# A change to a kernel

A Trainium2 kernel in raw Bass. Each change is traced through the code before it is run; then its result is given, and at the end why.

## The kernel

This version passes the check below. Parts that the changes do not touch are left out, as marked.

~~~python
from contextlib import ExitStack
import concourse.bass as bass
from concourse import mybir
F32 = mybir.dt.float32
BF16 = mybir.dt.bfloat16
F16 = mybir.dt.float16
U32 = mybir.dt.uint32
ALU = mybir.AluOpType
ACT = mybir.ActivationFunctionType
AX = mybir.AxisListType
P = 128
NEG = -1.0e30
# ... lines 13 to 15 left out
def build(nc, x, ctx_in, w, u, Wa, Wp, w_std, w_rec, Wi, bi, Wf, bf, ln_scale, gate_w, w_gate, w_up,
          w_down, out, NB=None, NE=None):
    B, T, D = x.shape
    H = w_std.shape[0]
    R = 8
    DH = D // H
    DS = DH - R
    KC = D // P
    E = gate_w.shape[1]
# ... lines 25 to 28 left out
    nb, ne = NB or B, NE or E
# ... lines 30 to 35 left out
    WSC = 256.0
# ... lines 37 to 39 left out
    with ExitStack() as whole:
        def sem(name):
            return whole.enter_context(nc.semaphore(name))
        def sbw(name, shape, dt=F32):
            return whole.enter_context(nc.sbuf_tensor(name, shape, dt))
        ps = whole.enter_context(nc.psum_tensor("ps", [P, 8, 512], F32))
        counts = sbw("counts", [P, E], U32)
        with ExitStack() as ctx:
            def sb(name, shape, dt=F32):
                return ctx.enter_context(nc.sbuf_tensor(name, shape, dt))
# ... lines 50 to 58 left out
            eps5 = sb("eps5", [P, 1])
            eps6 = sb("eps6", [P, 1])
# ... lines 61 to 70 left out
            zc = sb("zc", [P, KC, T])
# ... lines 72 to 88 left out
            ex = sb("ex", [P, KC, T])
            vT = sb("vT", [P, KC, T])
            gg = sb("gg", [P, KC, T])
            cc = sb("cc", [P, KC, T])
            gv = sb("gv", [P, KC, T])
# ... lines 94 to 103 left out
            qs = sb("qs", [P, KC, T])
            ks = sb("ks", [P, KC, T])
            vs = sb("vs", [P, D])
# ... lines 107 to 124 left out
            Lt = sb("Lt", [P, T])
            Rt = sb("Rt", [P, 4, T])
# ... lines 127 to 133 stand in the diff
            fe = sb("fe", [H, T])
# ... lines 135 to 138 left out
            fm = sb("fm", [H, T])
            efm = sb("efm", [H, T])
            dm = sb("dm", [P, 4, 4, T])
# ... lines 142 to 148 stand in the diff
            hrs = sb("hrs", [P, H])
            hn = sb("hn", [P, H, DH])
# ... lines 151 to 155 left out
            er = sb("er", [P, E])
            top = sb("top", [P, 8])
            er2 = sb("er2", [P, E])
            sel = sb("sel", [P, E])
            selb = sb("selb", [P, E], BF16)
# ... lines 161 to 167 stand in the diff
            kept = sb("kept", [P, E])
            key = sb("key", [P, E])
            key2 = sb("key2", [P, E])
            key3 = sb("key3", [P, E])
# ... lines 172 to 175 left out
            wpair = sb("wpair", [P, 8])
            junk = sb("junk", [P, 8, E])
            pos = sb("pos", [P, E])
            pair = sb("pair", [P, 8, 2], U32)
# ... lines 180 to 182 left out
            x1_ready = sem("x1_ready")
# ... lines 184 to 188 left out
            act_step = sem("act_step")
            dve_step = sem("dve_step")
# ... lines 191 to 206 left out
            e_ready = sem("e_ready")
# ... lines 208 to 218 left out
            q_ps = sem("q_ps")
# ... lines 220 to 226 stand in the diff
            nmT_ready = sem("nmT_ready")
            st_ps = sem("st_ps")
            p_ready = sem("p_ready")
# ... lines 230 to 234 left out
            kT2_free = sem("kT2_free")
            kT2_ready = sem("kT2_ready")
# ... lines 237 to 242 left out
            fm_ready = sem("fm_ready")
# ... lines 244 to 246 left out
            spread_ready = sem("spread_ready")
            l_ps = sem("l_ps")
            d_ready = sem("d_ready")
            qk_ps = sem("qk_ps")
            cm_ready = sem("cm_ready")
            vc_ps = sem("vc_ps")
            vc_ready = sem("vc_ready")
# ... lines 254 to 258 left out
            hvar_ready = sem("hvar_ready")
            hrs_ready = sem("hrs_ready")
            hn_ready = sem("hn_ready")
            x3_ready = sem("x3_ready")
            x3_go = sem("x3_go")
# ... lines 264 to 280 left out
            masks_ready = sem("masks_ready")
            zeros_ready = sem("zeros_ready")
# ... lines 283 to 315 stand in the diff
            block = ctx.enter_context(nc.Block())
# ... lines 317 to 380 left out
            def _(pool):
# ... lines 382 to 456 left out
                pool.sem_inc(vT_free, 1)
# ... lines 458 to 468 stand in the diff
                    pool.wait_ge(ctx_used, 1)
                    pool.sem_inc(ctx_used, -1)
                    pool.tensor_tensor(cc[:, :, 1:T], cc[:, :, 1:T], sq_[:, :, 0:T - 1], ALU.add).then_inc(den_ready, 1)
                def hold_ctx():
                    pool.tensor_copy(vTk[:, :, :], vT[:, :, :]).then_inc(pool_step, 1)
# ... lines 474 to 483 left out
                def second_residual():
                    pool.wait_ge(hn_ready, 1)
                    pool.sem_inc(hn_ready, -1)
                    pool.tensor_tensor(hw[:, :], hn[:, :, :].rearrange("p h d -> p (h d)"), lnsc[:, :], ALU.mult).then_inc(pool_step, 1)
# ... lines 488 to 491 left out
                    pool.tensor_tensor(x3[:, :], x2[:, :], hw[:, :], ALU.add).then_inc(x3_ready, 1)
# ... lines 493 to 499 stand in the diff
                    pool.wait_ge(pool_step, 1)
                    pool.sem_inc(pool_step, -1)
                    pool.tensor_scalar(key3[:, :], key3[:, :], ROUND, None, ALU.add)
                    pool.tensor_tensor(kept[:, :], kept[:, :], sel[:, :], ALU.mult)
                    pool.tensor_tensor(key2[:, :], key2[:, :], slot1[:, :], ALU.add).then_inc(pool_step, 1)
                    pool.wait_ge(pool_step, 1)
                    pool.sem_inc(pool_step, -1)
                    pool.tensor_scalar(key3[:, :], key3[:, :], ROUND, 1.0 - P * COLS, ALU.subtract, ALU.mult).then_inc(pool_step, 1)
                    pool.wait_ge(pool_step, 1)
                    pool.sem_inc(pool_step, -1)
                    pool.tensor_tensor(key[:, :], key2[:, :], key3[:, :], ALU.add).then_inc(pool_step, 1)
                    pool.wait_ge(pool_step, 1)
                    pool.sem_inc(pool_step, -1)
                    pool.tensor_tensor(key2[:, :], key[:, :], kept[:, :], ALU.mult).then_inc(key_ready, 1)
                def make_pairs():
# ... lines 515 to 521 stand in the diff
                    pool.tensor_scalar(miss[:, :], miss[:, :], -1.0, None, ALU.add)
                    pool.tensor_scalar(tok_f[:, :], tok_f[:, :], float(T), None, ALU.add).then_inc(pool_step, 1)
                    pool.wait_ge(pool_step, 1)
                    pool.sem_inc(pool_step, -1)
                    pool.tensor_tensor(slotf[:, :], miss[:, :], keys[:, :], ALU.add).then_inc(pool_step, 1)
# ... lines 527 to 531 left out
                def store_pairs():
                    for k in range(8):
                        pool.indirect_dma_start(out=slot_d[:, :], out_offset=bass.IndirectOffsetOnAxis(ap=slots[:, k:k + 1], axis=0),
                                                in_=pair[:, k, :], in_offset=None).then_inc(pairs_stored, 16)
                pool.wait_ge(tabs_ready, 1)
                pool.sem_inc(tabs_ready, -1)
                pool.wait_ge(scratch_set, 80)
# ... lines 539 to 569 stand in the diff
                step(nb + 2, ahead=False, attn=False, mlstm=False)
                step(nb + 3, ahead=False, attn=False, mlstm=False, route=False)
                pairs_done(nb)
# ... lines 573 to 575 left out
            def _(act):
# ... lines 577 to 592 left out
                def rstd_of(n, eps):
# ... lines 594 to 599 left out
                def exp_k():
                    act.wait_ge(kT_ps, 1)
                    act.sem_inc(kT_ps, -1)
                    act.activation(ex[:, :, :].rearrange("p k t -> p (k t)"), ps[:, KT_BANK, :], ACT.Exp,
                                   bias=nshift[:, :]).then_inc(e_ready, 1)
                def vT_copy():
# ... lines 606 to 610 left out
                    act.activation(vT[:, :, :].rearrange("p k t -> p (k t)"), ps[:, CT_BANK, :], ACT.Copy).then_inc(vT_ready, 1)
                def xnT_copy():
                    act.wait_ge(xnT_ps, 1)
                    act.sem_inc(xnT_ps, -1)
                    act.activation(xnT[:, :, :].rearrange("p k t -> p (k t)"), ps[:, XN_BANK, :], ACT.Copy).then_inc(xnT_ready, 1)
# ... lines 616 to 630 stand in the diff
                    act.activation(nmT[:, :], ps[:, NM_BANK, 0:T], ACT.Copy).then_inc(nmT_ready, 1)
                def exps(r):
                    return act.activation(pT[:, r, :, :].rearrange("p c t -> p (c t)"), ps[:, S_BANK + r, :], ACT.Exp)
                def row_sum_inverse():
                    act.wait_ge(sum_ps, 1)
                    act.sem_inc(sum_ps, -1)
# ... lines 637 to 642 stand in the diff
                    act.sem_inc(qT_ps, -1)
                    act.activation(qT[:, :, :].rearrange("p k t -> p (k t)"), ps[:, QT_BANK, :], ACT.Copy).then_inc(qT_ready, 1)
                def log_gates():
                    act.wait_ge(g_ps, 1)
                    act.sem_inc(g_ps, -1)
                    act.activation(ig[:, :], ps[0:H, G_BANK, 0:T], ACT.Identity, bias=gbias[0:H, :])
                    act.activation(fg[:, :], ps[32:32 + H, G_BANK, 0:T], ACT.Identity, bias=gbias[32:32 + H, :]).then_inc(act_step, 1)
                    act.wait_ge(act_step, 1)
                    act.sem_inc(act_step, -1)
# ... lines 652 to 654 left out
                    act.activation(fe[:, :], fa[:, :], ACT.Exp, scale=-1.0).then_inc(act_step, 1)
                    act.wait_ge(act_step, 1)
                    act.sem_inc(act_step, -1)
                    act.activation(fl[:, :], fe[:, :], ACT.Ln, bias=1.0).then_inc(lf_parts, 1)
                def efm_part():
                    act.wait_ge(fm_ready, 1)
                    act.sem_inc(fm_ready, -1)
                    act.activation(efm[:, :], fm[:, :], ACT.Exp, scale=-1.0).then_inc(efm_ready, 1)
# ... lines 663 to 673 stand in the diff
                    act.wait_ge(vc_ps, 1)
                    act.sem_inc(vc_ps, -1)
                    act.activation(vc[:, :, 0:DH - 1], ps[:, VC_BANK, :].rearrange("p (h d) -> p h d", h=H)[:, :, 0:DH - 1],
                                   ACT.Copy).then_inc(vc_ready, 1)
                def hT_copy():
                    act.wait_ge(hT_ps, 1)
                    act.sem_inc(hT_ps, -1)
                    act.activation(hT[:, :, :].rearrange("p c t -> p (c t)"), ps[:, HT_BANK, :], ACT.Copy).then_inc(hT_ready, 1)
                def raw_heads():
                    return ps[:, HB_BANK:HB_BANK + 2, 0:8 * (DH + 1)].rearrange("p b (h e) -> p b h e", e=DH + 1)
# ... lines 684 to 690 stand in the diff
                       .then_inc(hsq_ready, 1)
# ... lines 692 to 698 stand in the diff
                def zT_copy(i):
                    act.wait_ge(zT_ps, 1)
                    act.sem_inc(zT_ps, -1)
                    act.activation(zT[:, :, :].rearrange("p k t -> p (k t)"), ps[:, ZT_BANK, :], ACT.Copy).then_inc(zT_ready, 1)
                    act.dma_start(z_d[bass.ds(i * P, P), :], zn[:, :]).then_inc(zn_stored, 16)
                def router_exp():
                    act.wait_ge(nmx_ready, 1)
                    act.sem_inc(nmx_ready, -1)
                    act.activation(er[:, :], ps[:, R_BANK, 0:E], ACT.Exp, bias=nmx[:, :]).then_inc(er_ready, 1)
                def x1_copy():
                    act.wait_ge(x1_go, 1)
# ... lines 710 to 771 stand in the diff
                step(0, attn=False, mlstm=False, route=False, pairs=False)
                step(1, mlstm=False, route=False, pairs=False)
                step(2, route=False, pairs=False)
                step(3, pairs=False)
                with act.Fori(4, nb) as j:
# ... lines 777 to 782 left out
            def _(pe):
# ... lines 784 to 789 left out
                def k_turn():
                    pe.wait_ge(kn_ready, 1)
                    pe.sem_inc(kn_ready, -1)
                    turn(KT_BANK, lambda c: kn[:, c * P:(c + 1) * P], kT_ps)
# ... lines 794 to 797 left out
                def y_turn():
                    pe.wait_ge(y_ready, 1)
                    pe.sem_inc(y_ready, -1)
                    turn(YT_BANK, lambda c: yy[:, c, :], yT_ps)
                def xn_turn():
                    pe.wait_ge(xn_ready, 1)
                    pe.sem_inc(xn_ready, -1)
                    turn(XN_BANK, lambda c: xn[:, c * P:(c + 1) * P], xnT_ps)
# ... lines 806 to 816 left out
                def v():
                    for k in range(KC):
                        m = pe.matmul(ps[:, V_BANK, :], xnT[:, k, :], wv[:, k, :], start=(k == 0), stop=(k == KC - 1))
                    m.then_inc(v_ps, 1)
# ... lines 821 to 837 left out
                def scores_turned():
                    masks(S_BANK, mask_st)
                    for c in range(4):
                        for r in range(4):
                            pe.matmul(ps[:, S_BANK + r, c * T:(c + 1) * T], ks[32 * r:32 * r + 32, c, :],
                                      qs[32 * r:32 * r + 32, c, :], start=False, stop=False, skip_group_check=True)
# ... lines 844 to 849 left out
                def row_sums():
                    for r in range(4):
                        m = pe.matmul(ps[32 * r:32 * r + 32, SUM_BANK, :], onesf[:, 0:DH],
                                      pT[:, r, :, :].rearrange("p c t -> p (c t)"), start=True, stop=True)
                    m.then_inc(sum_ps, 1)
                def weighted_v():
# ... lines 856 to 861 left out
                def project():
                    pe.wait_ge(oT_ready, 1)
                    pe.sem_inc(oT_ready, -1)
                    for k in range(KC):
                        m = pe.matmul(ps[:, PR_BANK, :], oT[:, k, :], wp[:, k, :], start=(k == 0), stop=(k == KC - 1))
                    m.then_inc(att_ps, 1)
# ... lines 868 to 881 left out
                def spread_gates():
                    pe.matmul(ps[:, LT_BANK, 0:T], sel_l[:, :], a17[:, :], start=True, stop=True).then_inc(lt_ps, 1)
# ... lines 884 to 896 left out
                def centre():
                    for c in range(4):
                        m = pe.matmul(ps[:, VC_BANK, c * P:(c + 1) * P], kT2[:, c, :], cmat[:, :], start=True, stop=True)
                    m.then_inc(vc_ps, 1)
                def head_sums():
                    for c in range(4):
                        for r in range(4):
                            m = pe.matmul(ps[32 * r:32 * r + 32, HT_BANK, c * T:(c + 1) * T], vc[:, 4 * c + r, :],
                                          cm[:, r, c, :], start=True, stop=True)
                    m.then_inc(hT_ps, 1)
                def max_back():
                    pe.wait_ge(efm_ready, 1)
                    pe.sem_inc(efm_ready, -1)
                    pe.transpose(ps[:, EN_BANK, EN_COL:EN_COL + H], efm[:, :], ident[0:H, 0:H])
# ... lines 911 to 918 left out
                def z_turn():
                    pe.wait_ge(zn_ready, 1)
                    pe.sem_inc(zn_ready, -1)
                    turn(ZT_BANK, lambda c: zn[:, c * P:(c + 1) * P], zT_ps)
                def router():
                    pe.wait_ge(zT_ready, 1)
                    pe.sem_inc(zT_ready, -1)
                    for k in range(KC):
                        m = pe.matmul(ps[:, R_BANK, 0:E], zT[:, k, :], gw[:, k, :], start=(k == 0), stop=(k == KC - 1))
                    m.then_inc(rl_ps, 1)
                def places():
                    pe.wait_ge(sel_ready, 1)
                    pe.sem_inc(sel_ready, -1)
                    pe.matmul(ps[:, R_BANK, 64:64 + E], ustrict[:, :], selb[:, :], start=True, stop=False)
# ... lines 933 to 960 stand in the diff
                        scores()
                    if mlstm:
# ... lines 963 to 1015 stand in the diff
                step(1, mlstm=False, route=False, pairs=False)
                step(2, route=False, pairs=False)
                step(3, pairs=False)
                with pe.Fori(4, nb) as j:
                    step(j)
# ... lines 1021 to 1028 left out
            def _(dve):
# ... lines 1030 to 1088 left out
                def past_weights():
                    dve.wait_ge(g_ready, 1)
                    dve.sem_inc(g_ready, -1)
                    dve.tensor_tensor_scan(flat(sq_), flat(dtab), flat(gg), 0.0, ALU.mult, ALU.add).then_inc(past_ready, 1)
# ... lines 1093 to 1098 stand in the diff
                    dve.tensor_tensor_scan(flat(sp_), flat(dtab), flat(gv), 0.0, ALU.mult, ALU.add).then_inc(dve_step, 1)
                    dve.wait_ge(dve_step, 1)
                    dve.sem_inc(dve_step, -1)
                def add_past_ctx():
                    dve.tensor_tensor(cv[:, :, 1:T], cv[:, :, 1:T], sp_[:, :, 0:T - 1], ALU.add).then_inc(dve_step, 1)
                    dve.wait_ge(dve_step, 1)
                    dve.sem_inc(dve_step, -1)
                def wkv_inverse():
                    dve.wait_ge(den_ready, 1)
                    dve.sem_inc(den_ready, -1)
                    dve.reciprocal(rden[:, :, :], cc[:, :, :]).then_inc(dve_step, 1)
                    dve.wait_ge(dve_step, 1)
                    dve.sem_inc(dve_step, -1)
                def wkv_ratio():
                    dve.tensor_tensor(yy[:, :, :], cv[:, :, :], rden[:, :, :], ALU.mult).then_inc(y_ready, 1)
                def first_residual():
                    dve.wait_ge(yT_ps, 1)
                    dve.sem_inc(yT_ps, -1)
# ... lines 1117 to 1123 stand in the diff
                def row_max():
                    dve.wait_ge(s_ps, 1)
                    dve.sem_inc(s_ps, -1)
                    dve.tensor_reduce(nm[:, :].rearrange("p (r j) -> p r j", r=4)[:, :, 0:4],
                                      ps[:, S_BANK:S_BANK + 4, :].rearrange("p r (c t) -> p r c t", c=4), AX.X, ALU.max,
                                      negate=True).then_inc(nm_ready, 1)
                def divide_by_row_sums():
                    dve.wait_ge(o_ps, 1)
                    dve.sem_inc(o_ps, -1)
# ... lines 1133 to 1139 stand in the diff
                    dve.wait_ge(dve_step, 1)
                    dve.sem_inc(dve_step, -1)
                def gate_sums():
# ... lines 1143 to 1153 left out
                    dve.tensor_tensor_scan(cmx[:, :], onesf[0:H, :], a17[0:H, :], -3.0e38, ALU.mult, ALU.max).then_inc(dve_step, 1)
                    dve.wait_ge(dve_step, 1)
                    dve.sem_inc(dve_step, -1)
                    dve.tensor_scalar(nx17[0:H, :], cmx[:, :], -1.0, None, ALU.mult).then_inc(m_ready, 1)
# ... lines 1158 to 1164 stand in the diff
                def wide(t, n):
                    return t[:, :].unsqueeze(2).to_broadcast([P, H, n])
                def normalizer():
                    dve.wait_ge(nabs_ready, 1)
                    dve.sem_inc(nabs_ready, -1)
# ... lines 1170 to 1176 stand in the diff
                    dve.wait_ge(hsq_ready, 1)
                    dve.sem_inc(hsq_ready, -1)
# ... lines 1179 to 1202 stand in the diff
                    dve.sem_inc(zn_stored, -16)
                    norm(3, x3[:, :], zn[:, :], zn_ready)
                def router_max():
                    dve.wait_ge(rl_ps, 1)
                    dve.sem_inc(rl_ps, -1)
                    dve.tensor_reduce(nmx[:, :], ps[:, R_BANK, 0:E], AX.X, ALU.max, negate=True).then_inc(nmx_ready, 1)
                def choose():
                    dve.wait_ge(er_ready, 1)
                    dve.sem_inc(er_ready, -1)
                    dve.max(top[:, :], er[:, :]).then_inc(dve_step, 1)
                    dve.wait_ge(dve_step, 1)
                    dve.sem_inc(dve_step, -1)
                    dve.match_replace(er2[:, :], top[:, :], er[:, :], -1.0).then_inc(dve_step, 1)
                    dve.wait_ge(dve_step, 1)
# ... lines 1217 to 1242 stand in the diff
                    dve.tensor_reduce(wpair[:, :], junk[:, :, :], AX.X, ALU.add).then_inc(keys_ready, 1)
                def step(j, ahead=True, attn=True, mlstm=True, route=True, pairs=True):
# ... lines 1245 to 1302 stand in the diff
                dve.wait_ge(scale_parts, 1)
# ... lines 1304 to 1369 left out
            def sb(name, shape, dt=F32):
                return ctx.enter_context(nc.sbuf_tensor(name, shape, dt))
# ... lines 1372 to 1781 left out
~~~

## The check

Each version is built for the chip and then run in the instruction-level simulator with its race detector on. The run must end, and the outputs must be finite and agree with the reference within bounds. A version can fail by a data race, a semaphore race, a deadlock, NaN or inf, wrong values, a read of memory that it has not written, or a refusal by the build. The simulator fills memory that was never written with NaN and refuses most reads of bytes that still belong to an earlier tile.

## Change 1, to the kernel above

~~~diff
--- before.py
+++ after.py
@@ -127,7 +127,6 @@
             hT = sb("hT", [P, 4, T])
             nabs = sb("nabs", [P, H])
             hvar2 = sb("hvar2", [P, H])
-            hsc = sb("hsc", [P, H])
             ig = sb("ig", [H, T])
             fg = sb("fg", [H, T])
             fa = sb("fa", [H, T])
@@ -142,7 +141,7 @@
             cm = sb("cm", [P, 4, 4, T])
             enT = sb("enT", [P, H])
             nrm = sb("nrm", [P, H])
-            rn = sb("rn", [P, H])
+            nrm2 = sb("nrm2", [P, H])
             hsq = sb("hsq", [P, H, DH])
             hvar = sb("hvar", [P, H])
             hlv = sb("hlv", [P, H])
@@ -161,7 +160,6 @@
             selacc = sb("selacc", [P, E], BF16)
             s8 = sb("s8", [P, 1])
             r8 = sb("r8", [P, 1])
-            wsel = sb("wsel", [P, E])
             slot1 = sb("slot1", [P, E])
             trash = sb("trash", [P, 1])
             tok_f = sb("tok_f", [P, 1])
@@ -220,7 +218,6 @@
             k_ps = sem("k_ps")
             v_ps = sem("v_ps")
             qk_ready = sem("qk_ready")
-            v_ready = sem("v_ready")
             s_ps = sem("s_ps")
             nm_ready = sem("nm_ready")
             nmT_ps = sem("nmT_ps")
@@ -283,33 +280,36 @@
             tab_parts = sem("tab_parts")
             scale_parts = sem("scale_parts")
             vT_free = sem("vT_free")
-            places_taken = sem("places_taken")
-            yT_free = sem("yT_free")
-            ld_free = sem("ld_free")
-            KT_BANK = 2
-            CT_BANK = 1
-            YT_BANK = 1
-            XN_BANK = 0
-            Q_BANK = 2
+            cc_ready = sem("cc_ready")
+            qk0_taken = sem("qk0_taken")
+            qk3_taken = sem("qk3_taken")
+            d0_taken = sem("d0_taken")
+            sum_free = sem("sum_free")
+            en_taken = sem("en_taken")
+            KT_BANK = 0
+            CT_BANK = 7
+            YT_BANK = 3
+            XN_BANK = 3
+            Q_BANK = 5
             K_BANK = 0
-            V_BANK = 6
-            S_BANK = 0
-            NM_BANK = 6
-            SUM_BANK = 7
+            V_BANK = 1
+            S_BANK = 4
+            NM_BANK = 2
+            SUM_BANK = 2
             O_BANK = 4
-            PR_BANK = 5
-            QT_BANK = 7
-            G_BANK = 4
-            RT_BANK = 4
-            LT_BANK = 5
+            PR_BANK = 4
+            QT_BANK = 3
+            G_BANK = 0
+            RT_BANK = 3
+            LT_BANK = 0
             LD_BANK = 4
             QK_BANK = 0
-            VC_BANK = 5
+            VC_BANK = 1
             HT_BANK = 2
-            EN_BANK = 3
-            HB_BANK = 6
-            ZT_BANK = 6
-            R_BANK = 7
+            EN_BANK = 5
+            HB_BANK = 2
+            ZT_BANK = 1
+            R_BANK = 6
             EN_COL = 0
             blank = pT[:, :, :, :].rearrange("p a b t -> p (a b t)")[:, 0:2 * SLOTS // P].bitcast(U32)
             wraw = dm[:, :, :, :].rearrange("p a b t -> p (a b t)")
@@ -458,11 +458,11 @@
                 pool.sem_inc(kT2_free, 1)
                 pool.sem_inc(const_ready, 3)
                 def weigh_gg():
+                    pool.wait_ge(e_ready, 1)
+                    pool.sem_inc(e_ready, -1)
                     pool.tensor_tensor(gg[:, :, :], gam[:, :, :], ex[:, :, :], ALU.mult).then_inc(g_ready, 1)
                 def weigh_cc():
-                    pool.wait_ge(e_ready, 1)
-                    pool.sem_inc(e_ready, -1)
-                    pool.tensor_tensor(cc[:, :, :], zc[:, :, :], ex[:, :, :], ALU.mult)
+                    pool.tensor_tensor(cc[:, :, :], zc[:, :, :], ex[:, :, :], ALU.mult).then_inc(cc_ready, 1)
                 def add_past_weights():
                     pool.wait_ge(past_ready, 1)
                     pool.sem_inc(past_ready, -1)
@@ -493,7 +493,6 @@
                 def make_keys():
                     pool.wait_ge(pos_ready, 1)
                     pool.sem_inc(pos_ready, -1)
-                    pool.tensor_scalar(wsel[:, :], er[:, :], r8[:, :], 1.0 / WSC, ALU.mult, ALU.mult)
                     pool.tensor_scalar(kept[:, :], pos[:, :], float(CAP), None, ALU.is_lt)
                     pool.tensor_scalar(key3[:, :], pos[:, :], 0.5 - P / 2, 1.0 / P, ALU.add, ALU.mult)
                     pool.tensor_scalar(key2[:, :], pos[:, :], float(COLS), None, ALU.mult).then_inc(pool_step, 1)
@@ -515,7 +514,7 @@
                     pool.wait_ge(keys_ready, 1)
                     pool.sem_inc(keys_ready, -1)
                     pool.tensor_scalar(miss[:, :], keys[:, :], 0.0, trash[:, :], ALU.is_equal, ALU.mult)
-                    pool.tensor_copy(pair[:, :, 1].bitcast(F32), wpair[:, :])
+                    pool.tensor_scalar(pair[:, :, 1].bitcast(F32), wpair[:, :], r8[:, :], 1.0 / WSC, ALU.mult, ALU.mult)
                     pool.tensor_copy(pair[:, :, 0], tok_f[:, :].to_broadcast([P, 8])).then_inc(pool_step, 1)
                     pool.wait_ge(pool_step, 1)
                     pool.sem_inc(pool_step, -1)
@@ -539,31 +538,31 @@
                 pool.sem_inc(scratch_set, -80)
                 def pairs_done(n):
                     pool.wait_ge(pairs_stored, n * (16 * 8))
-                def step(j, ahead=True, attn=True, mlstm=True, route=True, pairs=True):
-                    if ahead:
+                def step(j, ahead=True, attn=True, mlstm=True, route=True, pairs=True, again=True):
+                    if ahead:
+                        weigh_gg()
                         weigh_cc()
-                        weigh_gg()
+                    if pairs:
+                        make_keys()
                     if route:
                         second_residual()
                     if ahead:
                         add_past_weights()
                     if pairs:
+                        if again:
+                            pairs_done(j - 4)
+                        make_pairs()
                         store_pairs()
                     if attn:
                         spread_ctx()
-                    if route:
-                        make_keys()
-                    if pairs:
-                        pairs_done(j - 3)
-                    if route:
-                        make_pairs()
                     if ahead:
                         hold_ctx()
                 step(0, attn=False, mlstm=False, route=False, pairs=False)
                 step(1, mlstm=False, route=False, pairs=False)
                 step(2, route=False, pairs=False)
                 step(3, pairs=False)
-                with pool.Fori(4, nb) as j:
+                step(4, again=False)
+                with pool.Fori(5, nb) as j:
                     step(j)
                 step(nb, ahead=False)
                 step(nb + 1, ahead=False, attn=False)
@@ -616,15 +615,15 @@
                 def q_copy():
                     act.wait_ge(q_ps, 1)
                     act.sem_inc(q_ps, -1)
-                    act.activation(qs[:, :, :].rearrange("p k t -> p (k t)"), ps[:, Q_BANK, :], ACT.Copy).then_inc(qk_ready, 1)
+                    act.activation(qs[:, :, :].rearrange("p k t -> p (k t)"), ps[:, Q_BANK, :], ACT.Copy)
                 def k_copy():
                     act.wait_ge(k_ps, 1)
                     act.sem_inc(k_ps, -1)
-                    act.activation(ks[:, :, :].rearrange("p k t -> p (k t)"), ps[:, K_BANK, :], ACT.Copy)
+                    act.activation(ks[:, :, :].rearrange("p k t -> p (k t)"), ps[:, K_BANK, :], ACT.Copy).then_inc(qk_ready, 1)
                 def v_copy():
                     act.wait_ge(v_ps, 1)
                     act.sem_inc(v_ps, -1)
-                    act.activation(vs[:, :], ps[:, V_BANK, :], ACT.Copy).then_inc(v_ready, 1)
+                    act.activation(vs[:, :], ps[:, V_BANK, :], ACT.Copy)
                 def nmT_copy():
                     act.wait_ge(nmT_ps, 1)
                     act.sem_inc(nmT_ps, -1)
@@ -637,6 +636,7 @@
                     act.activation(lsum[:, :], ps[:, SUM_BANK, :], ACT.Ln).then_inc(act_step, 1)
                     act.wait_ge(act_step, 1)
                     act.sem_inc(act_step, -1)
+                    act.sem_inc(sum_free, 1)
                     act.activation(rinv[:, :], lsum[:, :], ACT.Exp, scale=-1.0).then_inc(rinv_ready, 1)
                 def qT_copy():
                     act.wait_ge(qT_ps, 1)
@@ -663,11 +663,11 @@
                 def rt_copy():
                     act.wait_ge(rt_ps, 1)
                     act.sem_inc(rt_ps, -1)
-                    act.activation(Rt[:, :, :].rearrange("p c t -> p (c t)"), ps[:, RT_BANK, :], ACT.Copy)
+                    act.activation(Rt[:, :, :].rearrange("p c t -> p (c t)"), ps[:, RT_BANK, :], ACT.Copy).then_inc(spread_ready, 1)
                 def lt_copy():
                     act.wait_ge(lt_ps, 1)
                     act.sem_inc(lt_ps, -1)
-                    act.activation(Lt[:, :], ps[:, LT_BANK, 0:T], ACT.Copy).then_inc(spread_ready, 1)
+                    act.activation(Lt[:, :], ps[:, LT_BANK, 0:T], ACT.Copy)
                 def exp_log_d(r):
                     return act.activation(dm[:, r, :, :].rearrange("p c t -> p (c t)"), ps[:, LD_BANK + r, :], ACT.Exp)
                 def centred_copy():
@@ -684,7 +684,7 @@
                 def head_squares():
                     act.wait_ge(raw_ps, 1)
                     act.sem_inc(raw_ps, -1)
-                    act.activation(enT[:, :], ps[:, EN_BANK, EN_COL:EN_COL + H], ACT.Identity, bias=eps6[:, :])
+                    act.activation(enT[:, :], ps[:, EN_BANK, EN_COL:EN_COL + H], ACT.Identity, bias=eps6[:, :]).then_inc(en_taken, 1)
                     act.activation(nabs[:, :].rearrange("p (b h) -> p b h", b=2), raw_heads()[:, :, :, DH], ACT.Abs)\
                        .then_inc(nabs_ready, 1)
                     act.activation(hsq[:, :, :].rearrange("p (b h) d -> p b h d", b=2), raw_heads()[:, :, :, 0:DH], ACT.Square)\
@@ -692,7 +692,7 @@
                 def head_rstd():
                     act.wait_ge(hvar_ready, 1)
                     act.sem_inc(hvar_ready, -1)
-                    act.activation(hlv[:, :], hvar2[:, :], ACT.Ln, scale=1.0 / DH, bias=eps6[:, :]).then_inc(act_step, 1)
+                    act.activation(hlv[:, :], hvar2[:, :], ACT.Ln).then_inc(act_step, 1)
                     act.wait_ge(act_step, 1)
                     act.sem_inc(act_step, -1)
                     act.activation(hrs[:, :], hlv[:, :], ACT.Exp, scale=-0.5).then_inc(hrs_ready, 1)
@@ -710,62 +710,55 @@
                     act.sem_inc(x1_go, -1)
                     act.activation(x1[:, :], x1n[:, :], ACT.Copy).then_inc(x1_ready, 1)
                 def step(j, ahead=True, attn=True, mlstm=True, route=True, pairs=True):
-                    if route:
-                        hT_copy()
-                    if mlstm:
-                        centred_copy()
                     if ahead:
                         rstd_of(0, eps5)
                     if route:
-                        head_squares()
+                        act.wait_ge(l_ps, 1)
+                        act.sem_inc(l_ps, -1)
+                        exp_log_d(0).then_inc(d0_taken, 1)
+                        for r in (2, 3, 1):
+                            exp_log_d(r).then_inc(d_ready, 1)
                     if ahead:
                         exp_k()
                     if attn:
                         xnT_copy()
+                    if pairs:
+                        router_exp()
+                    if route:
+                        hT_copy()
+                        head_squares()
+                    if ahead:
+                        vT_copy()
                     if route:
                         head_rstd()
-                    if ahead:
-                        vT_copy()
+                    if mlstm:
+                        centred_copy()
+                        rstd_of(2, eps5)
+                    if attn:
+                        x1_copy()
+                        q_copy()
+                        k_copy()
+                        v_copy()
                     if route:
                         rstd_of(3, eps5)
                     if mlstm:
-                        rstd_of(2, eps5)
-                    if attn:
-                        k_copy()
-                        q_copy()
-                    if route:
-                        zT_copy(j - 3)
-                    if mlstm:
                         qT_copy()
+                        log_gates()
                     if attn:
                         nmT_copy()
-                    if mlstm:
-                        log_gates()
-                    if route:
-                        router_exp()
+                    if ahead:
+                        rstd_of(1, eps5)
+                    if route:
+                        zT_copy(j - 3)
                     if attn:
-                        x1_copy()
                         act.wait_ge(st_ps, 1)
                         act.sem_inc(st_ps, -1)
-                        for r in range(4):
-                            a = exps(r)
-                        a.then_inc(p_ready, 1)
-                        v_copy()
+                        for r in (3, 2, 1):
+                            exps(r)
+                        exps(0).then_inc(p_ready, 1)
                     if mlstm:
+                        lt_copy()
                         rt_copy()
-                        lt_copy()
-                        act.wait_ge(l_ps, 1)
-                        act.sem_inc(l_ps, -1)
-                        for r in range(3):
-                            exp_log_d(r).then_inc(d_ready, 1)
-                        exp_log_d(3).then_inc(act_step, 1)
-                        act.wait_ge(act_step, 1)
-                        act.sem_inc(act_step, -1)
-                        act.sem_inc(d_ready, 1)
-                        act.sem_inc(ld_free, 1)
-                    if ahead:
-                        rstd_of(1, eps5)
-                    if mlstm:
                         efm_part()
                     if attn:
                         row_sum_inverse()
@@ -933,28 +926,53 @@
                     pe.matmul(ps[:, R_BANK, 64:64 + E], onesb[:, :], selacc[:, :], start=False, stop=True).then_inc(pos_ps, 1)
                 def step(j, ahead=True, attn=True, mlstm=True, route=True, pairs=True):
                     if route:
-                        max_back()
+                        pe.wait_ge(d0_taken, 1)
+                        pe.sem_inc(d0_taken, -1)
+                    if mlstm:
+                        weighted_v()
+                    if route:
+                        pe.wait_ge(qk0_taken, 1)
+                        pe.sem_inc(qk0_taken, -1)
+                    if ahead:
+                        k_turn()
+                    if pairs:
+                        router()
+                    if route:
+                        pe.wait_ge(qk3_taken, 1)
+                        pe.sem_inc(qk3_taken, -1)
+                    if attn:
+                        xn_turn()
+                    if route:
+                        pe.wait_ge(cm_ready, 1)
+                        pe.sem_inc(cm_ready, -1)
+                        head_sums()
                     if ahead:
                         ctx_turn()
                     if mlstm:
-                        weighted_v()
-                    if route:
+                        pe.wait_ge(kT2_ready, 1)
+                        pe.sem_inc(kT2_ready, -1)
+                        centre()
+                    if route:
+                        max_back()
                         heads_back()
-                    if attn:
-                        xn_turn()
-                    if ahead:
-                        k_turn()
-                    if mlstm:
-                        pe.wait_ge(vc_ready, 1)
-                        pe.sem_inc(vc_ready, -1)
-                        project()
+                    if pairs:
+                        places()
                     if attn:
                         pe.wait_ge(xnT_ready, 1)
                         pe.sem_inc(xnT_ready, -1)
                         k()
+                    if mlstm:
+                        project()
+                    if route:
+                        pe.wait_ge(en_taken, 1)
+                        pe.sem_inc(en_taken, -1)
+                    if attn:
                         q()
-                    if route:
-                        z_turn()
+                    if mlstm:
+                        pe.wait_ge(vc_ready, 1)
+                        pe.sem_inc(vc_ready, -1)
+                    if attn:
+                        v()
                     if mlstm:
                         query_turn()
                     if attn:
@@ -963,53 +981,34 @@
                         pe.wait_ge(qT_ready, 1)
                         pe.sem_inc(qT_ready, -1)
                         gates()
-                    if route:
-                        router()
+                    if ahead:
+                        y_turn()
+                    if route:
+                        z_turn()
                     if attn:
                         max_turn()
+                        scores_turned()
                         pe.wait_ge(nmT_ready, 1)
                         pe.sem_inc(nmT_ready, -1)
-                        scores_turned()
                         minus_max()
-                        v()
                     if mlstm:
                         pe.wait_ge(m_ready, 1)
                         pe.sem_inc(m_ready, -1)
+                        spread_gates()
                         spread_sums()
-                    if route:
-                        places()
-                    if mlstm:
-                        spread_gates()
                     if attn:
                         pe.wait_ge(p_ready, 1)
                         pe.sem_inc(p_ready, -1)
-                    if ahead:
-                        y_turn()
-                    if route:
-                        pe.wait_ge(places_taken, 1)
-                        pe.sem_inc(places_taken, -1)
+                        row_sums()
                     if mlstm:
                         pe.wait_ge(spread_ready, 1)
                         pe.sem_inc(spread_ready, -1)
                         log_d()
-                    if ahead:
-                        pe.wait_ge(yT_free, 1)
-                        pe.sem_inc(yT_free, -1)
+                    if attn:
+                        pe.wait_ge(sum_free, 1)
+                        pe.sem_inc(sum_free, -1)
                     if mlstm:
                         qk()
-                        pe.wait_ge(ld_free, 1)
-                        pe.sem_inc(ld_free, -1)
-                    if attn:
-                        pe.wait_ge(v_ready, 1)
-                        pe.sem_inc(v_ready, -1)
-                        row_sums()
-                        pe.wait_ge(kT2_ready, 1)
-                        pe.sem_inc(kT2_ready, -1)
-                        centre()
-                    if mlstm:
-                        pe.wait_ge(cm_ready, 1)
-                        pe.sem_inc(cm_ready, -1)
-                        head_sums()
                 step(0, attn=False, mlstm=False, route=False, pairs=False)
                 pe.wait_ge(wts_scaled, 1)
                 pe.sem_inc(wts_scaled, -1)
@@ -1093,6 +1092,8 @@
                 def weighted_ctx():
                     dve.wait_ge(vT_ready, 1)
                     dve.sem_inc(vT_ready, -1)
+                    dve.wait_ge(cc_ready, 1)
+                    dve.sem_inc(cc_ready, -1)
                     dve.tensor_tensor(gv[:, :, :], gg[:, :, :], vT[:, :, :], ALU.mult)
                     dve.tensor_tensor(cv[:, :, :], cc[:, :, :], vT[:, :, :], ALU.mult).then_inc(ctx_used, 1)
                 def past_ctx():
@@ -1117,7 +1118,6 @@
                     dve.tensor_tensor(x1n[:, :], xt[:, :], ps[:, YT_BANK, :], ALU.add).then_inc(dve_step, 1)
                     dve.wait_ge(dve_step, 1)
                     dve.sem_inc(dve_step, -1)
-                    dve.sem_inc(yT_free, 1)
                     dve.sem_inc(x_free, 1)
                     dve.sem_inc(x1_go, 1)
                     stats(1, x1n[:, :])
@@ -1133,7 +1133,13 @@
                     dve.wait_ge(rinv_ready, 1)
                     dve.sem_inc(rinv_ready, -1)
                     dve.tensor_tensor(flat(oT), ps[:, O_BANK, :], rinv[:, :], ALU.mult).then_inc(oT_ready, 1)
+                def x2_free():
+                    dve.wait_ge(x3_ready, 1)
+                    dve.sem_inc(x3_ready, -1)
+                    dve.sem_inc(x3_go, 1)
                 def add_attention():
+                    dve.wait_ge(x1_ready, 1)
+                    dve.sem_inc(x1_ready, -1)
                     dve.wait_ge(att_ps, 1)
                     dve.sem_inc(att_ps, -1)
                     dve.tensor_tensor(x2[:, :], x1[:, :], ps[:, PR_BANK, :], ALU.add).then_inc(dve_step, 1)
@@ -1158,7 +1164,7 @@
                     dve.tensor_tensor(fm[:, :], cum[:, :], cmx[:, :], ALU.add).then_inc(dve_step, 1)
                     dve.wait_ge(dve_step, 1)
                     dve.sem_inc(dve_step, -1)
-                    dve.tensor_scalar(fm[:, :], fm[:, :], -86.0, None, ALU.max).then_inc(fm_ready, 1)
+                    dve.tensor_scalar(fm[:, :], fm[:, :], -50.0, None, ALU.max).then_inc(fm_ready, 1)
                 def decayed_scores(r):
                     return dve.scalar_tensor_tensor(cm[:, r, :, :].rearrange("p c t -> p (c t)"), ps[:, QK_BANK + r, :], QSCALE,
                                                     dm[:, r, :, :].rearrange("p c t -> p (c t)"), ALU.mult, ALU.mult)
@@ -1170,7 +1176,7 @@
                     dve.scalar_tensor_tensor(nrm[:, :], nabs[:, :], 1e-6, enT[:, :], ALU.add, ALU.max).then_inc(dve_step, 1)
                     dve.wait_ge(dve_step, 1)
                     dve.sem_inc(dve_step, -1)
-                    dve.reciprocal(rn[:, :], nrm[:, :]).then_inc(dve_step, 1)
+                    dve.scalar_tensor_tensor(nrm2[:, :], nrm[:, :], 1e-6, nrm[:, :], ALU.mult, ALU.mult).then_inc(dve_step, 1)
                     dve.wait_ge(dve_step, 1)
                     dve.sem_inc(dve_step, -1)
                 def head_var():
@@ -1179,24 +1185,15 @@
                     dve.tensor_reduce(hvar[:, :], hsq[:, :, :], AX.X, ALU.add).then_inc(dve_step, 1)
                     dve.wait_ge(dve_step, 1)
                     dve.sem_inc(dve_step, -1)
-                    dve.tensor_tensor(hvar[:, :], hvar[:, :], rn[:, :], ALU.mult).then_inc(dve_step, 1)
-                    dve.wait_ge(dve_step, 1)
-                    dve.sem_inc(dve_step, -1)
-                    dve.tensor_tensor(hvar2[:, :], hvar[:, :], rn[:, :], ALU.mult).then_inc(hvar_ready, 1)
+                    dve.scalar_tensor_tensor(hvar2[:, :], hvar[:, :], 1.0 / DH, nrm2[:, :], ALU.mult, ALU.add).then_inc(hvar_ready, 1)
                 def head_norm():
                     dve.wait_ge(hrs_ready, 1)
                     dve.sem_inc(hrs_ready, -1)
-                    dve.tensor_tensor(hsc[:, :], hrs[:, :], rn[:, :], ALU.mult).then_inc(dve_step, 1)
-                    dve.wait_ge(dve_step, 1)
-                    dve.sem_inc(dve_step, -1)
                     dve.tensor_tensor(hn[:, :, :].rearrange("p (b h) d -> p b h d", b=2),
                                       ps[:, HB_BANK:HB_BANK + 2, 0:8 * (DH + 1)].rearrange("p b (h e) -> p b h e", e=DH + 1)[:, :, :, 0:DH],
-                                      hsc[:, :].rearrange("p (b h) -> p b h", b=2).unsqueeze(3).to_broadcast([P, 2, 8, DH]),
+                                      hrs[:, :].rearrange("p (b h) -> p b h", b=2).unsqueeze(3).to_broadcast([P, 2, 8, DH]),
                                       ALU.mult).then_inc(hn_ready, 1)
                 def third_stats():
-                    dve.wait_ge(x3_ready, 1)
-                    dve.sem_inc(x3_ready, -1)
-                    dve.sem_inc(x3_go, 1)
                     stats(3, x3[:, :])
                 def third_norm():
                     dve.wait_ge(zn_stored, 16)
@@ -1217,26 +1214,24 @@
                     dve.sem_inc(dve_step, -1)
                     dve.tensor_scalar(sel[:, :], er2[:, :], 0.0, None, ALU.is_lt)
                     dve.tensor_scalar(selb[:, :], er2[:, :], 0.0, None, ALU.is_lt).then_inc(sel_ready, 1)
-                    dve.tensor_reduce(s8[:, :], top[:, :], AX.X, ALU.add).then_inc(dve_step, 1)
-                    dve.wait_ge(dve_step, 1)
-                    dve.sem_inc(dve_step, -1)
-                    dve.reciprocal(r8[:, :], s8[:, :])
                 def take_places():
                     dve.wait_ge(pos_ps, 1)
                     dve.sem_inc(pos_ps, -1)
                     dve.tensor_copy(pos[:, :], ps[:, R_BANK, 64:64 + E]).then_inc(pos_ready, 1)
-                    dve.tensor_tensor(selacc[:, :], selacc[:, :], selb[:, :], ALU.add).then_inc(places_taken, 1)
+                    dve.tensor_tensor(selacc[:, :], selacc[:, :], selb[:, :], ALU.add)
                 def best_keys():
                     dve.wait_ge(key_ready, 1)
                     dve.sem_inc(key_ready, -1)
+                    dve.tensor_reduce(s8[:, :], top[:, :], AX.X, ALU.add)
                     dve.max(keys[:, :], key2[:, :]).then_inc(dve_step, 1)
                     dve.wait_ge(dve_step, 1)
                     dve.sem_inc(dve_step, -1)
+                    dve.reciprocal(r8[:, :], s8[:, :])
                     dve.tensor_tensor(junk[:, :, :], key2[:, :].unsqueeze(1).to_broadcast([P, 8, E]),
                                       keys[:, :].unsqueeze(2).to_broadcast([P, 8, E]), ALU.is_equal).then_inc(dve_step, 1)
                     dve.wait_ge(dve_step, 1)
                     dve.sem_inc(dve_step, -1)
-                    dve.tensor_tensor(junk[:, :, :], junk[:, :, :], wsel[:, :].unsqueeze(1).to_broadcast([P, 8, E]),
+                    dve.tensor_tensor(junk[:, :, :], junk[:, :, :], er[:, :].unsqueeze(1).to_broadcast([P, 8, E]),
                                       ALU.mult).then_inc(dve_step, 1)
                     dve.wait_ge(dve_step, 1)
                     dve.sem_inc(dve_step, -1)
@@ -1245,58 +1240,63 @@
                     if ahead:
                         key_stats()
                         key_norm()
+                    if route:
+                        dve.wait_ge(qk_ps, 1)
+                        dve.sem_inc(qk_ps, -1)
+                        dve.sem_inc(kT2_free, 1)
+                        dve.wait_ge(d_ready, 1)
+                        dve.sem_inc(d_ready, -1)
+                        decayed_scores(0).then_inc(qk0_taken, 1)
+                        decayed_scores(2)
+                        dve.wait_ge(d_ready, 1)
+                        dve.sem_inc(d_ready, -1)
+                        decayed_scores(3).then_inc(qk3_taken, 1)
+                        dve.wait_ge(d_ready, 1)
+                        dve.sem_inc(d_ready, -1)
+                        decayed_scores(1).then_inc(cm_ready, 1)
                     if mlstm:
                         divide_by_row_sums()
+                    if pairs:
+                        router_max()
+                        choose()
+                    if ahead:
+                        past_weights()
+                    if pairs:
+                        take_places()
                     if route:
                         normalizer()
                         head_var()
+                    if ahead:
+                        weighted_ctx()
+                    if route:
                         head_norm()
-                    if ahead:
-                        past_weights()
-                        weighted_ctx()
-                    if route:
-                        third_stats()
+                    if pairs:
+                        best_keys()
+                    if ahead:
+                        past_ctx()
+                    if route:
+                        x2_free()
                     if mlstm:
                         add_attention()
                         stats(2, x2[:, :])
-                    if route:
-                        third_norm()
+                    if ahead:
+                        add_past_ctx()
+                    if route:
+                        third_stats()
                     if mlstm:
                         norm(2, x2[:, :], qn[:, :], qn_ready)
                     if ahead:
                         wkv_inverse()
+                    if route:
+                        third_norm()
+                    if ahead:
+                        wkv_ratio()
                     if attn:
                         row_max()
-                    if route:
-                        router_max()
-                    if ahead:
-                        past_ctx()
+                    if ahead:
+                        first_residual()
                     if mlstm:
                         gate_sums()
-                    if ahead:
-                        add_past_ctx()
-                    if route:
-                        choose()
-                    if ahead:
-                        wkv_ratio()
-                    if route:
-                        take_places()
-                    if attn:
-                        dve.wait_ge(x1_ready, 1)
-                        dve.sem_inc(x1_ready, -1)
-                    if ahead:
-                        first_residual()
-                    if mlstm:
-                        dve.wait_ge(qk_ps, 1)
-                        dve.sem_inc(qk_ps, -1)
-                        dve.sem_inc(kT2_free, 1)
-                        for r in range(4):
-                            dve.wait_ge(d_ready, 1)
-                            dve.sem_inc(d_ready, -1)
-                            a = decayed_scores(r)
-                        a.then_inc(cm_ready, 1)
-                    if route:
-                        best_keys()
                     if ahead:
                         norm(1, x1n[:, :], xn[:, :], xn_ready)
                 step(0, attn=False, mlstm=False, route=False, pairs=False)
~~~

### Trace

1. The hunks in order.
   - `hsc`, `rn`, `wsel` and `v_ready` go; `nrm2` comes.
   - New semaphores: `cc_ready`, `qk0_taken`, `qk3_taken`, `d0_taken`, `sum_free`, `en_taken`. Removed: `places_taken`, `yT_free`, `ld_free`.
   - Most PSUM banks are renumbered.
   - Pool: `weigh_gg` comes first, `make_keys`/`make_pairs` move to `pairs`, and `again` is new.
   - ACT: the copies move their increments, `exp_log_d` moves to the next step, and the Ln loses its scale and bias.
   - PE and DVE: orders are rewritten.
   - `fm` clamps at -50, and `r8` is computed in `best_keys`.

2. PE bank order within a full step j: O 4, KT 0, R 6, XN 3, HT 2, CT 7, VC 1, EN 5, HB 2-3, R 6 again, K 0, PR 4, Q 5, V 1, QT 3, S 4-7, G 0, YT 3, ZT 1, NM 2, S 4-7, LT 0, RT 3, SUM 2, LD 4-7, QK 0-3. Each reuse needs the earlier reader finished.

3. Start of step j, where LD 4-7 and QK 0-3 are live.
   - ACT reads bank 4, then 6, 7, 5. `weighted_v` (bank 4) waits `d0_taken`, which rides on the bank 4 read.
   - `k_turn` (0) waits `qk0_taken`, on `decayed_scores(0)`.
   - `router` (6) comes after that. `decayed_scores(0)` needed the first `d_ready`, which is the end of `exp_log_d(2)`, so bank 6 is read.
   - `xn_turn` (3) waits `qk3_taken`.
   - HT (2), CT (7), VC (1) and EN (5) follow `cm_ready`, which comes after the third `d_ready` and `decayed_scores(1)`.
   - Three increments meet three waits.

4. Is HB (2-3) safe over XN and HT? `heads_back` needs `hT_copy`, and `xnT_copy` stands before it on ACT, a strict FIFO. K (0) over KT: `k()` waits `xnT_ready`, and `exp_k` precedes that copy. Q (5) over EN is closed by `en_taken`. PR (4) over O is closed by `oT_ready`.

5. `places_taken` is gone: can `scores` write bank 6 while `take_places` reads it? DVE runs `take_places`, then `add_attention` and `stats(2)`. ACT's `rstd_of(2)` needs those stats and precedes `k_copy`, which raises `qk_ready`. The wait on `qk_ready` is in left-out lines. The old map had K and S both at bank 0, so that wait had to precede the masks. The same chain frees bank 4 (PR), 5 (Q) and 7 (CT, by `vT_copy`). Every step with pairs and attn also has mlstm.

6. Bank 3: `query_turn` needs `qn_ready`, which comes after DVE's `head_norm`. `y_turn` follows `qT_ready`. RT over YT: `spread_sums` waits `m_ready` from `gate_sums`, which stands after `first_residual`. This replaces `yT_free`.

7. Bank 1: `v()` waits `vc_ready`. `z_turn` needs `third_norm`, which needs `rstd_of(3)`, after `v_copy` on ACT. QK over ZT: `spread_ready` comes from `rt_copy`, after `zT_copy`. Bank 2: NM is released by `nmT_ready`, SUM by `sum_free`. Bank 0: G is read before `m_ready`, LT before `spread_ready`.

8. `v_copy` without an increment: `weighted_v` reads `vs` a step later. `exps(0).then_inc(p_ready, 1)` comes after `v_copy` on ACT and PE waits it. `q_copy` likewise precedes `k_copy`. Both reads are covered.

9. `x1`: `x1_copy` of step j reads `x1n`, and `first_residual` of step j rewrites it. That needs `yT_ps`, and `y_turn` follows `qk_ready`, hence `x1_copy`. `x1` is overwritten in step j+1 only after `rstd_of(2)`, thus after `add_attention` read it. `x1_ready` goes 1, 0, 1 without overlap.

10. `kT2_free`: initial 1, taken by Pool's `spread_ctx` in step 1. Pool step 2 blocks until DVE raises it in step 3, which needs only `key_norm` and PE's `qk` of step 2.
    - PE step 2 `centre` takes the `kT2_ready` of Pool step 1, so that count matches.
    - In step 3 DVE frees it, Pool spreads, then PE's `centre` proceeds. No item of DVE's step 3 before the increment needs Pool's blocked tail. At nb+1 and nb+2 the same pairing drains.
    - `vc` is rewritten by `centred_copy` after `centre`, which PE issues after `head_sums`; `hT_copy` precedes it too.

11. Deadlock in a middle step.
    - ACT `router_exp` needs `router`, after `k_turn`, whose `kn_ready` DVE raises first. `choose` gets `er_ready`; `past_weights` gets `g_ready`, as Pool starts with `weigh_gg`.
    - `take_places` needs `places`, after `heads_back`, after `hT_copy`. Pool `make_keys` gets `pos_ready`, then `second_residual` gets `hn_ready`; DVE's `best_keys` follows `head_norm`.
    - `x2_free` gets `x3_ready`. `rstd_of(2)`, then `k_copy`/`v_copy`, then `rstd_of(3)`, `third_norm`, `row_max`, `y_turn`, `first_residual`, `z_turn`, `max_turn` run in compatible orders. No cycle appears.

12. Pool hazards.
    - `cc` is written, DVE waits `cc_ready` before `weighted_ctx`, and `add_past_weights` waits `ctx_used`. `ex` is overwritten only after the next `kn_ready`, which follows that wait on DVE.

13. Pair counts: batches stored before step j are steps 4 to j-1, j-4 of them, so `pairs_done(j - 4)` waits for exactly all. Step 4 has none and uses `again=False`. Step nb+3 waits nb-1, and the end waits nb. Could `step(4)` be one too many? Only for nb of 4 or less; B is not printed.

14. Do ACT, PE and DVE run nb+3 with pairs? Their tails are left out. ACT's six lines fit `step(j)`, four tail steps and a decorator. PE's tail, with any final count, is also unseen.

15. `r8`: `s8` is reduced before `dve.max`, whose `dve_step` is waited before `reciprocal`. The Trainium skill's VectorE page warns of unsynchronised same-engine reads, and this one has the wait. Pool reads `r8` after `keys_ready`, a later DVE instruction. The next write of `r8` needs the next `key_ready`, after `make_pairs`. `er` is next overwritten only after `nmx_ready`, which follows `best_keys`. The scale by `r8/WSC` moved after the sum, with equal value.

16. Head norm: raw·rn·rsqrt(mean(raw²)·rn² + 1e-6) equals raw·rsqrt(mean(raw²) + 1e-6·nrm²). Can it overflow? At the clamp nrm = e^50 ≈ 5.2e21. The order (nrm·1e-6)·nrm gives about 2.7e37, below 3.4e38. The running max includes the current position, so `fm` rarely reaches -50, and there the head is near zero anyway. `hvar2` carries 1/DH, so the plain Ln is right. `unsqueeze(3)` on `hrs` has the shape `hsc` had.

17. Weighing: every bank reuse found an ordering and no wait cycle appeared. The riskiest access is `scores` over bank 6 after `places_taken` vanished, closed by `rstd_of(2, eps5)` before `k_copy`. Remaining doubt lies in unseen tails and the value of nb. The forecast is a pass.

Verdict before the run: it passes the check (chance of passing: 80 in 100).

### Result

The version failed with a data race.

~~~text
RaceCondition: Single-core race (core 0)
READ(gv) without proper synchronization with prior op WRITE(gv) which is DVE instruction #22, but this READ is only synchronized with DVE instructions through #20.
Prior Instruction I-2971 : DVE TensorTensor out=[dt.float32@gv_set:[[512, 128], [1, 512]]] in=[dt.float32@gg_set:[[512, 128], [1, 512]], dt.float32@vT_set:[[512, 128], [1, 512]]] op=AluOpType.mult 
Current Instruction I-2973 : DVE TensorScalarPtr out=[dt.float32@sp__set:[[512, 128], [1, 512]]] in=[dt.float32@dtab_set:[[512, 128], [1, 512]], 0, dt.float32@gv_set:[[512, 128], [1, 512]]] op0=AluOpType.mult reverse0=False op1=AluOpType.add reverse1=False apply_transpose=False is_tensor_scalar_addr=False is_scalar_tensor_tensor=True is_tensor_tensor_scan=True negate_second_output=False  update:S[dve_step]++1
~~~

## Trying a fix

The message says that I-2973, the scan in `past_ctx`, reads `gv` while synchronized with DVE only through #20; the write, I-2971 in `weighted_ctx`, is #22. That write carries no increment. The old order put `wkv_inverse` before `past_ctx`: its `den_ready` wait follows Pool's wait on `ctx_used`, raised by the later `cv` multiply, so it also ordered `gv`. The change moves `past_ctx` ahead of that wait. In step 0 nothing stands between write and scan. The `dve_step` waits of `best_keys` cover it only with `pairs`. A repair must have DVE wait for the `gv` write. Raising `dve_step` there and taking it before `weighted_ctx` ends keeps the new order and leaves no count for `best_keys`. The `cv` read follows the scan's waited increment; no other printed read shows the slip.

~~~diff
--- before.py
+++ after.py
@@ -1095,6 +1095,8 @@
                     dve.wait_ge(cc_ready, 1)
                     dve.sem_inc(cc_ready, -1)
-                    dve.tensor_tensor(gv[:, :, :], gg[:, :, :], vT[:, :, :], ALU.mult)
+                    dve.tensor_tensor(gv[:, :, :], gg[:, :, :], vT[:, :, :], ALU.mult).then_inc(dve_step, 1)
                     dve.tensor_tensor(cv[:, :, :], cc[:, :, :], vT[:, :, :], ALU.mult).then_inc(ctx_used, 1)
+                    dve.wait_ge(dve_step, 1)
+                    dve.sem_inc(dve_step, -1)
                 def past_ctx():
                     dve.tensor_tensor_scan(flat(sp_), flat(dtab), flat(gv), 0.0, ALU.mult, ALU.add).then_inc(dve_step, 1)
~~~

The wait makes the `gv` write complete before the scan in every step, including 0 to 3. `dve_step` is zero on entry, goes to one and back to zero, so no later wait can be met early, and the wait depends only on an instruction already issued, so it adds no deadlock. The race stopped the run in its first step, so a later fault over PSUM banks, the unprinted tails or the value of `nb` may still show. Chance of passing: 77 in 100.

The patched version passed the check.

The run confirms that completing the `gv` write before the scan removes the race; the patched version was not run on a chip. The patch cures the fault. It gives up only the freedom of `head_norm` and later DVE work to start before that write ends. The cause says "In step 0 nothing stands between write and scan"; the `cv` multiply does. The forecast's "stopped the run in its first step" is likely, but the message prints no step.

## Why change 1 failed

The rule comes from the message: a DVE read must be synchronized with an earlier DVE write of the same bytes. Queue order is not counted.

On a chip, the Trainium skill's VectorE page says one intervening DVE op removed the measured stale read. The `cv` product is such an op, so harm looks unlikely. That is a measurement, not a guarantee, and this pair was not run on a chip.

The trace in hindsight. No step visited `past_ctx`. Step 11 followed DVE's new order only for wait cycles. Step 12, "Pool hazards", covered `cc` and `ex` and passed by the `gv` line in the same function. Step 17 then forecast a pass, having weighed bank reuse and cycles rather than SBUF values passed from one DVE instruction to the next.

The assumption left unchecked was that moving `past_ctx` ahead of `wkv_inverse` took no ordering away. The diff prints `weighted_ctx()`, `past_ctx()` and the place where `wkv_inverse()` now stands, and the kernel prints the latter's two waits. Walking step 0 with `attn`, `mlstm`, `route` and `pairs` off leaves `weighted_ctx` directly before `past_ctx`.

Step 15 applied this very rule to `s8` and `r8`, closing it by a `dve_step` wait, but the trace took it to no other DVE pair. Steps 3, 8 and 13 hold, and the patched version keeps those parts.

To carry over. When the order of DVE routines changes, and waits move with them or are passed over, list each DVE write and each later DVE read of the same bytes, and find what wait or explicit drain on DVE still covers the pair. An increment on the write is not enough unless DVE is ordered after it by a wait, direct or through another engine, or by an explicit drain. Repeat this for the prologue steps, where flags remove the routines that would otherwise stand between.
